# A change to a kernel

A Trainium2 kernel in raw Bass. Each change is traced through the code before it is run; then its result is given, and at the end why.

## The inputs

The reference program's inputs, by name, type and shape:

~~~text
x: float32 [16, 128, 256]
cond_2048: float32 [16, 256]
L0_cond_coupling: float32 [256, 256]
L0_cond_bias: float32 [256]
L0_ffn_W_router: float32 [8, 256]
L0_ffn_W_sgate: float32 [1, 256]
L0_ffn_Ws_gate_up: float32 [256, 1408]
L0_ffn_Ws_down: float32 [704, 256]
L0_ffn_We_gate_up: float32 [8, 256, 352]
L0_ffn_We_down: float32 [8, 176, 256]
~~~

## The kernel

This version passes the check below. Parts that the changes do not touch are left out, as marked.

~~~python
import math
import numpy as np
from contextlib import ExitStack
import concourse.bass as bass
from concourse import mybir
F32 = mybir.dt.float32
F16 = mybir.dt.float16
BF16 = mybir.dt.bfloat16
U32 = mybir.dt.uint32
ALU = mybir.AluOpType
ACT = mybir.ActivationFunctionType
AX = mybir.AxisListType
P = 128
B, T, N = 16, 128, 256
KC = N // P
CB = KC * B
STEPS = 8
BLOCKS = T // STEPS
TOK = STEPS * B
STAGES = 4 * STEPS
E, I_MOE, I_SH = 8, 176, 704
F = E * I_MOE + I_SH
TILES = -(-F // P)
FP = TILES * P
GROUP = 4
UPS = 3
GROUPS = -(-TILES // GROUP)
DT, EPSILON, ALPHA, BETA, CLAMP = 0.01, 0.08, 0.7, 0.8, 20.0
C = [0.5 * DT, 0.5 * DT, DT, DT / 6.0]
SHIFT = ALPHA / BETA
A1 = C[0] * EPSILON
PB = A1 * BETA
PG = A1 * C[0]
W3 = 11184811 / 2.0 ** 25
W1 = 1.0 - 2.0 * W3
P_IN_Q = [1.0 - PB, 2.0 * (1.0 - PB + PB ** 2), (1.0 - 2.0 * PB + 2.0 * PB ** 2 - 2.0 * PB ** 3) / 3.0]
P_NEXT = 1.0 - PB / 3.0 * (6.0 - 6.0 * PB + 4.0 * PB ** 2 - 2.0 * PB ** 3)
Q_NEXT = [PG / 3.0 * x for x in (1.0 - 2.0 * PB + 2.0 * PB ** 2 - 2.0 * PB ** 3, 2.0 - 2.0 * PB + 2.0 * PB ** 2,
# ... lines 39 to 46 left out
SQUARE = [math.sqrt(c / 3.0) for c in C]
LINEAR = [C[0] + 1.0, C[1], C[2], C[3] + W1]
def err(z):
    return float(np.float32(z)) - z
# ... lines 51 to 53 left out
P_LOW, P_HIGH = [C[0] * (c - SHIFT) / Q_NEXT[0] for c in (-CLAMP, CLAMP)]
P_IN_V1 = -P_IN_Q[0] * Q_NEXT[0] / R2_Q1
P_IN_Y3 = -P_IN_Q[1] * Q_NEXT[0]
P_IN_Y4 = -P_IN_Q[2] * Q_NEXT[0] / R4_Q1
UP_AT = [(3, 3), (4, 4), (6, 6), (7, 7), (9, 10), (11, 11), (12, 12), (13, 13), (15, 15), (16, 16), (18, 19),
         (20, 20), (22, 22), (23, 24), (26, 26), (27, 28), (29, 29)]
SILU_AT = [u[1] + 1 for u in UP_AT]
HIDE_AT = [5, 8, 11, 12, 13, 14, 15, 18, 19, 20, 21, 22, 25, 26, 29, 30, 31]
TURN_AT = 13
SPREAD_AT = [14, 17, 21, 25, 30]
COPY_AT = [SPREAD_AT[j // GROUP] + 1 + (j % GROUP) // 2 for j in range(TILES)]
WEIGH_AT = [16, 17, 18, 20, 21, 22, 24, 25, 26, 28, 29, 30, 34, 37, 38, 40, 41]
POOL_AT = {0, 1, 3, 10, 11, 12, *WEIGH_AT}
DOWN_AT = [17, 18, 19, 21, 23, 24, 25, 27, 28, 30, 31, 33, 37, 40, 41, 42, 46]
FINISH_AT = [STAGES + 16, STAGES + 17]
# ... lines 69 to 72 left out
def units(st):
    halves = sum(u.count(st) for u in UP_AT)
    downs = DOWN_AT.count(st) + DOWN_AT.count(st + STAGES) + (st == 0)
    return 6 * halves + 8 * downs + 4 * SPREAD_AT.count(st)
WARM = [min(6, max(0, 11 - units(st))) for st in range(STAGES)]
W_PARTS = 8
W_COLS = KC * 2 * F // W_PARTS
SUM_AT = 7
MOST_AT = SUM_AT + W_PARTS
HI_AT = MOST_AT + 5
LO_AT = ([HI_AT + 1] + [s for s in range(HI_AT + 2, STAGES) for _ in range(2)]
         + [STAGES + s for s in (0, 1, 2, 3, 4, 6, 7, 9, 10, 16, 17, 23, 24)])
assert len(LO_AT) == 2 * TILES and all(s > HI_AT + i // 2 for i, s in enumerate(LO_AT))
W_STEPS = 7
HALF = STEPS // 2
X_FIRST = [15, 16]
X_AT = [1, 3]
SPLIT_FIRST = [2, 5]
SPLIT_NEXT = [17, 18, 19, 20]
SPLIT_AT = [23, 24, 27, 28]
ROUTE_OPS = 8
ROUTE_AT = {2: (1,), 3: (2,), 6: (3,), 7: (4,), 9: (6,), 10: (7,)}
ROUTE_MID = {1: (0,)}
ROUTE_LATE = {7: (5,)}
def program(nc, x, cond, coupling, bias, w_up, w_down, w_route, identity, spread, iota, e_base, out):
    ctx = ExitStack()
    with ctx:
        def sb(name, shape, dt=F32):
            return ctx.enter_context(nc.sbuf_tensor(name, shape, dt))
        def pb(name):
            return ctx.enter_context(nc.psum_tensor(name, [P, 512], F32))
        def sem(name):
            return ctx.enter_context(nc.semaphore(name))
        xs = sb("xs", [P, T, KC, B])
        cf = sb("cf", [P, KC, N])
        bias_s = sb("bias_s", [P, KC])
# ... lines 109 to 111 left out
        ident = sb("ident", [P, P])
# ... lines 113 to 117 left out
        c16 = sb("c16", [P, 2, KC, N], F16)
# ... lines 119 to 122 left out
        ident_u = sb("ident_u", [P, P], BF16)
        bias_c = sb("bias_c", [P, KC])
        most = sb("most", [P, 2])
        w_sum = sb("w_sum", [P, W_PARTS])
        most1 = sb("most1", [1, 2])
        ebits = sb("ebits", [P, 2], U32)
        scale = sb("scale", [P, 2])
        unscale = sb("unscale", [P, 2])
        c_un = sb("c_un", [P, 4])
        q_trace = sb("q_trace", [P, KC, STEPS, B])
        q_raw = sb("q_raw", [P, KC, B])
        q_in = [None] + [sb(f"q{k}", [P, KC, B]) for k in (2, 3, 4)]
        p_first = sb("p_first", [P, KC, B])
        p_now = sb("p_now", [P, KC, B])
        p_sum = sb("p_sum", [P, KC, B])
        th_hi = sb("th_hi", [P, KC, B], F16)
        th_lo = sb("th_lo", [P, KC, B], F16)
        cubic = sb("cubic", [P, KC, B])
        force = sb("force", [P, KC, B])
        v1 = sb("v1", [P, KC, B])
        y3 = sb("y3", [P, KC, B])
        y4 = sb("y4", [P, KC, B])
# ... lines 145 to 154 left out
        which = sb("which", [P, 8], U32)
# ... lines 156 to 171 left out
        route_ps = pb("route_ps")
        up_ps = [pb(f"up_ps{i}") for i in range(UPS)]
        down_ps = pb("down_ps")
        th_ps = pb("th_ps")
        square_ps = pb("square_ps")
        th, square = [ps[:, 0:CB].rearrange("p (m b) -> p m b", m=KC) for ps in (th_ps, square_ps)]
        comb_tp = route_ps[0:96, 64:128].bitcast(BF16)
        in_cf = sem("in_cf")
        in_core = sem("in_core")
        in_const = sem("in_const")
        in_x = sem("in_x")
        in_w = sem("in_w")
        in_wd = sem("in_wd")
        setup_v = sem("setup_v")
        setup_t = sem("setup_t")
        setup_a = sem("setup_a")
        zeroed = sem("zeroed")
        x_biased = sem("x_biased")
        x_split = sem("x_split")
        ident_cast = sem("ident_cast")
        w_summed = sem("w_summed")
        w_scaled = sem("w_scaled")
        w_turned = sem("w_turned")
# ... lines 195 to 217 left out
        silu_ready = sem("silu_ready")
        hidden_ready = sem("hidden_ready")
        weighed = sem("weighed")
        down_ready = sem("down_ready")
        out_ready = sem("out_ready")
        stored = sem("stored")
        SETUP_V = 12
        PARTS = 7
        block = ctx.enter_context(nc.Block())
        def q0_of(i):
            return q_trace[:, :, (i - 1) % STEPS, :]
        def blocks(block_of):
            for b in range(BLOCKS):
                block_of(b)
        def ffn_stages(b, st):
            return [(f, at) for f, at in ((b - 2, st + STAGES), (b - 1, st)) if 0 <= f < BLOCKS]
        def tail_stages():
            return [x for st in range(FINISH_AT[-1] + 1) for x in ffn_stages(BLOCKS, st)]
        @block.sync
        def _(sync):
            sync.dma_start(cf[:], coupling).then_inc(in_cf, 16)
            sync.dma_start(ident[:], identity).then_inc(in_cf, 16)
            sync.dma_start(bias_s[:], bias).then_inc(in_core, 16)
            sync.dma_start(xs[:, 0:STEPS], x[:, 0:STEPS]).then_inc(in_x, 16)
            sync.dma_start(q_raw[:], cond).then_inc(in_core, 16)
            sync.dma_start(q_trace[:, :, STEPS - 1, :], cond).then_inc(in_core, 16)
            sync.dma_start(p_first[:], cond).then_inc(in_core, 16)
            sync.dma_start(wf[:], w_up).then_inc(in_w, 16)
            sync.dma_start(xs[:, STEPS:T], x[:, STEPS:T]).then_inc(in_x, 16)
            sync.dma_start(wr[:], w_route).then_inc(in_const, 16)
            sync.dma_start(iota_s[:], iota).then_inc(in_const, 16)
            sync.dma_start(e_s[:], e_base).then_inc(in_const, 16)
            sync.dma_start(sel[:], spread).then_inc(in_const, 16)
            sync.dma_start(wd[:, 0:TILES - 1, :], w_down[0:(TILES - 1) * P, :].rearrange(
                "(j p) n -> p j n", p=P)).then_inc(in_wd, 16)
            sync.dma_start(wd[0:F % P, TILES - 1, :], w_down[(TILES - 1) * P:F, :]).then_inc(in_wd, 16)
            def store(f):
                sync.wait_ge(out_ready, KC * (f + 1))
                sync.dma_start(out[:, :, bass.ts(f, TOK)], out_s[:]).then_inc(stored, 16)
            for f in range(BLOCKS):
                store(f)
            sync.wait_ge(stored, 16 * BLOCKS)
        w_flat = wf[:].rearrange("p k h f -> p (k h f)")
        hidden_flat = hidden[:].rearrange("p j t -> p (j t)")
        def upper(x, steps):
            return x[:, steps].rearrange("p t m b -> p (t m b)").bitcast(BF16)[:, 1::2]
        def flat(x, steps):
            return x[:, steps].rearrange("p t m b -> p (t m b)")
        def w_tile(j):
            cols = slice(j * P, min(F, (j + 1) * P))
            return (wf[:].rearrange("p k h f -> p (k h) f")[:, :, cols],
                    w16[:, 0].rearrange("p k h f -> p (k h) f")[:, :, cols],
                    w16[:, 1].rearrange("p k h f -> p (k h) f")[:, :, cols])
        @block.scalar
        def _(act):
            act.wait_ge(zeroed, 2)
            nc.scalar.activation(gate_t[:], gate_t[:], ACT.Silu)
            act.wait_ge(in_core, 4 * 16)
            nc.scalar.activation(bias_c[:], bias_s[:], ACT.Copy, bias=-SHIFT, scale=1.0).then_inc(setup_a, 1)
            act.wait_ge(setup_a, 1)
            def bias_x(b, m):
                act.wait_ge(in_x, 32 if b else 16)
                nc.scalar.activation(xb[:, bass.ts(b, STEPS), m, :], xs[:, bass.ts(b, STEPS), m, :],
                                     ACT.Identity, bias=bias_c[:, m:m + 1], scale=1.0).then_inc(x_biased, 1)
            for m in range(KC):
                bias_x(0, m)
            def prepare(n):
                if SUM_AT <= n < SUM_AT + W_PARTS:
                    act.wait_ge(in_w, 16)
                    part = n - SUM_AT
                    if part:
                        act.wait_ge(w_summed, part)
                    nc.scalar.activation(hidden_flat[:, 0:W_COLS], w_flat[:, bass.ts(part, W_COLS)], ACT.Abs,
                                         accum_out=w_sum[:, part:part + 1]).then_inc(w_summed, 1)
                if HI_AT <= n < HI_AT + TILES:
                    act.wait_ge(w_scaled, W_STEPS)
                    w, w_hi, _ = w_tile(n - HI_AT)
                    nc.scalar.mul(w_hi, w, scale[:, 1:2]).then_inc(w_hi_ready, 1)
                b, st = n // STAGES, n % STAGES
                for m, at in enumerate(X_AT if b else X_FIRST):
                    if st == at and b + 1 < BLOCKS:
                        bias_x(b + 1, m)
            def tanh(b, st):
                if st % 4:
                    q = q_in[st % 4]
                else:
                    q = q_raw
                if isinstance(b, int) and b == 0 and st == 0:
                    act.wait_ge(in_core, 4 * 16)
                else:
                    act.wait_ge(q_ready, b * STAGES + st)
                nc.scalar.activation(th_hi[:], q[:], ACT.Tanh).then_inc(hi_ready, 1)
                nc.scalar.activation(th, q[:], ACT.Tanh).then_inc(tanh_ready, 1)
                if st % 4 == 0:
                    t = (b * STAGES + st) // 4
                    if t:
                        act.wait_ge(q_clipped, t)
                    q = q0_of(st // 4)
                else:
                    q = q[:]
                nc.scalar.activation(square, q, ACT.Square, scale=SQUARE[st % 4]).then_inc(squared, 1)
            def ffn(f, st):
                if st == 0:
                    act.wait_ge(q_clipped, (f + 1) * STEPS)
                    if not (isinstance(f, int) and f == 0):
                        act.wait_ge(up_ready, f * TILES)
                    nc.scalar.copy(q_hi[:], q_trace[:].rearrange("p m t b -> p m (t b)")).then_inc(q_split, 1)
                if st == 2:
                    act.wait_ge(routed, f * ROUTE_OPS + 1)
                    nc.scalar.activation(gate_t[:], logit[:, E:E + 1], ACT.Tanh, scale=0.5).then_inc(gate_ready, 1)
                if st == 7:
                    act.wait_ge(routed, f * ROUTE_OPS + 5)
                    nc.scalar.mul(prob[:], best[:, 0:2], share[:, 0:1]).then_inc(prob_ready, 1)
                if st in (11, 12):
                    act.wait_ge(parted, f * PARTS + (3, 5)[st - 11])
                    if st == 11:
                        nc.scalar.copy(comb3[:, 0, 0:E + 1], comb[:]).then_inc(parted, 1)
                    else:
                        nc.scalar.copy(comb3[:, 1, 0:E + 1], comb_r[:]).then_inc(parted, 1)
                if st == TURN_AT + 1:
                    act.wait_ge(turned, f + 1)
                    nc.scalar.copy(comb_t[:], comb_tp).then_inc(turned_copied, 1)
                for j in range(TILES):
                    if SILU_AT[j] == st:
                        act.wait_ge(up_ready, f * TILES + j + 1)
                        if not (isinstance(f, int) and f * TILES + j < 4):
                            act.wait_ge(hidden_ready, f * TILES + j - 3)
                        nc.scalar.activation(act_s[:, j % 4, :], up_ps[(f * TILES + j) % UPS][:, 0:TOK], ACT.Silu,
                                             scale=unscale[:, 1:2]).then_inc(silu_ready, 1)
                    if COPY_AT[j] == st:
                        act.wait_ge(spread_ready, f * GROUPS + j // GROUP + 1)
                        if not (isinstance(f, int) and f == 0):
                            act.wait_ge(weighed, f * TILES + j - TILES + 1)
                        nc.scalar.copy(comb_s[:, j, :], route_ps[:, (j % GROUP) * TOK:(j % GROUP + 1) * TOK]
                                       ).then_inc(comb_copied, 1)
            def one_block(b):
                for st in range(STAGES):
                    tanh(b, st)
                    prepare(b * STAGES + st)
                    for f, at in ffn_stages(b, st):
                        ffn(f, at)
# ... lines 359 to 362 left out
        def _(pe):
            def turn(col):
                return nc.tensor.matmul(route_ps[0:1, 0:P], most[:, col:col + 1], ident[:], start=True, stop=True)
            def widen(col):
                return nc.tensor.matmul(route_ps[:, 0:1], ones[0:1, :], most1[0:1, col:col + 1], start=True,
                                        stop=True)
            pe.wait_ge(in_cf, 2 * 16)
            pe.wait_ge(setup_v, 1)
            turn(0).then_inc(setup_t, 1)
            pe.wait_ge(setup_v, 2)
            widen(0).then_inc(setup_t, 1)
            def prepare(n):
                if n == MOST_AT:
                    pe.wait_ge(w_scaled, 1)
                    turn(1).then_inc(w_turned, 1)
                if n == MOST_AT + 1:
                    pe.wait_ge(w_scaled, 2)
                    widen(1).then_inc(w_turned, 1)
            def couple(b, st):
                n = b * STAGES + st
                if n == 0:
                    pe.wait_ge(setup_v, 10)
                else:
                    pe.wait_ge(q_ready, n)
                if st % (4 * HALF) == 0:
                    pe.wait_ge(x_split, 4 * b + 2 + 2 * (st // (4 * HALF)))
                t = b * STEPS + st // 4
                at = slice(t, t + 1)
                for x, piece in enumerate((upper(xb, at), upper(x_rest, at), flat(x_low, at))):
                    nc.tensor.matmul(coup_ps[:, 0:CB], ident_u[:], piece, start=x == 0, stop=False,
                                     skip_group_check=True)
                if n > STAGES:
                    for _ in range(WARM[st - 1]):
                        nc.tensor.matmul(coup_ps[:, 2 * P:3 * P], c16[:, 0, 0, 0:P], c16[:, 0, 0, 0:P],
                                         start=False, stop=True, skip_group_check=True)
                pe.wait_ge(hi_ready, n + 1)
                for part in range(2):
                    for m in range(KC):
                        for k in range(KC):
                            nc.tensor.matmul(coup_ps[:, m * B:(m + 1) * B], c16[:, part, k, m * P:(m + 1) * P],
                                             th_hi[:, k, :], start=False, stop=False, skip_group_check=True)
                pe.wait_ge(lo_ready, b * STAGES + st + 1)
                for m in range(KC):
                    for k in range(KC):
                        last = nc.tensor.matmul(coup_ps[:, m * B:(m + 1) * B], c16[:, 0, k, m * P:(m + 1) * P],
                                                th_lo[:, k, :], start=False, stop=True, skip_group_check=True)
                last.then_inc(summands, 1)
            def ffn(f, st):
                first_block = isinstance(f, int) and f == 0
                if st == 0:
                    pe.wait_ge(q_clipped, (f + 1) * STEPS)
                    if not first_block:
                        pe.wait_ge(comb_copied, f * TILES)
                    for k in range(KC):
                        last = nc.tensor.matmul(route_ps[:, 0:E + 1], q_trace[:, k, :, :], wr[:, k, :],
                                                start=k == 0, stop=k == KC - 1)
                    last.then_inc(logits_ready, 1)
                if st == TURN_AT:
                    pe.wait_ge(parted, (f + 1) * PARTS)
                    if first_block:
                        pe.wait_ge(ident_cast, 1)
                    nc.tensor.transpose(comb_tp, comb3[:].rearrange("p a b -> p (a b)"), ident_b[:]
                                        ).then_inc(turned, 1)
                for g in range(GROUPS):
                    if SPREAD_AT[g] == st:
                        if g == 0:
                            pe.wait_ge(turned_copied, f + 1)
                        else:
                            pe.wait_ge(comb_copied, f * TILES + g * GROUP)
                        tiles = range(g * GROUP, min(TILES, (g + 1) * GROUP))
                        for j in tiles:
                            last = nc.tensor.matmul(route_ps[:, (j % GROUP) * TOK:(j % GROUP + 1) * TOK],
                                                    sel[:, j * P:(j + 1) * P], comb_t[:], start=True, stop=True)
                        last.then_inc(spread_ready, 1)
                for j in range(TILES):
                    for h in range(2):
                        if UP_AT[j][h] == st:
                            if j == h == 0:
                                pe.wait_ge(q_split, (KC + 1) * (f + 1))
                            if h == 0:
                                if first_block:
                                    pe.wait_ge(w_hi_ready, j + 1)
                                    pe.wait_ge(w_lo_ready, 2 * (j + 1))
                                if not (first_block and j < UPS):
                                    pe.wait_ge(hidden_ready, f * TILES + j - UPS + 1)
                            n = 0
                            for k in range(KC):
                                for part, q in ((0, q_hi), (0, q_lo), (1, q_hi)):
                                    last = nc.tensor.matmul(
                                        up_ps[(f * TILES + j) % UPS][:, h * TOK:(h + 1) * TOK],
                                        w16[:, part, k, h, j * P:(j + 1) * P], q[:, k, :],
                                        start=n == 0, stop=n == 3 * KC - 1)
                                    n += 1
                            if h:
                                last.then_inc(up_ready, 1)
                for j in range(TILES):
                    if DOWN_AT[j] == st:
                        pe.wait_ge(weighed, f * TILES + j + 1)
                        if j == 0 and not first_block:
                            pe.wait_ge(out_ready, KC * f)
                        for m in range(KC):
                            last = nc.tensor.matmul(down_ps[:, m * TOK:(m + 1) * TOK],
                                                    wd[:, j, m * P:(m + 1) * P], hidden[:, j, :],
                                                    start=j == m == 0, stop=j == TILES - 1,
                                                    skip_group_check=True)
                        last.then_inc(down_ready, 1)
            def one_block(b):
                for st in range(STAGES):
                    couple(b, st)
                    prepare(b * STAGES + st)
                    if b == 1 and st == 0:
                        pe.wait_ge(in_wd, 2 * 16)
                        pe.wait_ge(in_const, 4 * 16)
                    for f, at in ffn_stages(b, st)[::-1]:
                        ffn(f, at)
# ... lines 478 to 485 left out
        def _(dve):
            done = [0]
            def step(ins):
                done[0] += 1
                ins.then_inc(setup_v, 1)
                dve.wait_ge(setup_v, done[0])
            nc.vector.memset(w_sum[:], 0.0).then_inc(zeroed, 1)
            nc.vector.memset(gate_t[:], 0.0).then_inc(zeroed, 1)
            nc.vector.memset(ones[:], 1.0)
            nc.vector.memset(comb3[:], 0.0)
            nc.vector.memset(w16[:, :, :, :, F:FP], 0.0)
            nc.vector.memset(wd[(F % P):P, TILES - 1, :], 0.0)
            dve.wait_ge(in_cf, 2 * 16)
            step(nc.vector.tensor_reduce(most[:, 0:1], cf[:], AX.XY, ALU.max, apply_absolute_value=True))
            dve.wait_ge(setup_t, 1)
            step(nc.vector.reduce_max(most1[0:1, 0:1], route_ps[0:1, 0:P], AX.X))
            def power(x, col):
                e = ebits[:, col:col + 1]
                if x == 0:
                    return nc.vector.tensor_copy(most[:, col:col + 1], route_ps[:, 0:1])
                if x == 1:
                    return nc.vector.tensor_scalar(e, most[:, col:col + 1].bitcast(U32), 0x7F800000, None,
                                                   ALU.bitwise_and)
                if x == 2:
                    return nc.vector.tensor_scalar(e, e, float(61 << 23), None, ALU.max)
                if x == 3:
                    return nc.vector.tensor_scalar(scale[:, col:col + 1].bitcast(U32), e, -1.0, float(268 << 23),
                                                   ALU.mult, ALU.add)
                return nc.vector.tensor_scalar(unscale[:, col:col + 1].bitcast(U32), e, float(-(14 << 23)), None,
                                               ALU.add)
            dve.wait_ge(setup_t, 2)
            for x in range(5):
                step(power(x, 0))
            step(nc.vector.tensor_scalar(c16[:, 0], cf[:], scale[:, 0:1], None, ALU.mult))
            step(nc.vector.scalar_tensor_tensor(c16[:, 1], cf[:], scale[:, 0:1], c16[:, 0], ALU.mult,
                                                ALU.subtract))
            step(nc.vector.tensor_scalar(ident_u[:], ident[:], scale[:, 0:1], None, ALU.mult))
            for k in (0, 2, 3):
                last = nc.vector.tensor_scalar(c_un[:, k:k + 1], unscale[:, 0:1], C[k], None, ALU.mult)
            step(last)
            dve.wait_ge(in_core, 4 * 16)
            step(nc.vector.tensor_scalar(p_now[:], p_first[:], SHIFT, C[0] / Q_NEXT[0], ALU.subtract, ALU.mult))
            assert done[0] == SETUP_V
            def split_x(b, part):
                first = b * STEPS + part // 2 * HALF
                steps = slice(first, first + HALF)
                if part % 2 == 0:
                    dve.wait_ge(x_biased, KC * (b + 1))
                    op = nc.vector.scalar_tensor_tensor(flat(x_rest, steps), flat(xb, steps), 1.0,
                                                        upper(xb, steps), ALU.mult, ALU.subtract)
                else:
                    dve.wait_ge(x_split, 4 * b + part)
                    op = nc.vector.scalar_tensor_tensor(flat(x_low, steps), flat(x_rest, steps), 1.0,
                                                        upper(x_rest, steps), ALU.mult, ALU.subtract)
                op.then_inc(x_split, 1)
            split_x(0, 0)
            split_x(0, 1)
            def prepare(n):
                if n == 2:
                    nc.vector.tensor_copy(ident_b[:], ident[:]).then_inc(ident_cast, 1)
                if n == MOST_AT:
                    dve.wait_ge(w_summed, W_PARTS)
                    nc.vector.reduce_sum(most[:, 1:2], w_sum[:], AX.X).then_inc(w_scaled, 1)
                if n == MOST_AT + 1:
                    dve.wait_ge(w_turned, 1)
                    nc.vector.reduce_max(most1[0:1, 1:2], route_ps[0:1, 0:P], AX.X).then_inc(w_scaled, 1)
                if n == MOST_AT + 2:
                    dve.wait_ge(w_turned, 2)
                if MOST_AT + 2 <= n < MOST_AT + 5:
                    for x in ((0, 1), (2, 3), (4,))[n - MOST_AT - 2]:
                        if x:
                            dve.wait_ge(w_scaled, x + 2)
                        power(x, 1).then_inc(w_scaled, 1)
                b, st = n // STAGES, n % STAGES
                if b == 0 and st in SPLIT_FIRST:
                    split_x(0, 2 + SPLIT_FIRST.index(st))
                at = SPLIT_AT if b else SPLIT_NEXT
                if b + 1 < BLOCKS and st in at:
                    split_x(b + 1, at.index(st))
                for i, at in enumerate(LO_AT):
                    if at == n:
                        w, w_hi, w_lo = [x[:, KC * (i % 2):KC * (i % 2 + 1)] for x in w_tile(i // 2)]
                        if i % 2 == 0:
                            dve.wait_ge(w_hi_ready, i // 2 + 1)
                        nc.vector.scalar_tensor_tensor(w_lo, w, scale[:, 1:2], w_hi, ALU.mult, ALU.subtract
                                                       ).then_inc(w_lo_ready, 1)
            def scan_stage(b, st, slot, mid, late):
                i, k = st // 4, st % 4
                n = b * STAGES + st
                t = b * STEPS + i
                q = q_in[k][:] if k else q0_of(i)
                def add(out, q, factor, to):
                    return nc.vector.scalar_tensor_tensor(out, q, factor, to, ALU.mult, ALU.add)
                def add_to_p():
                    add(p_sum[:], q, Q_NEXT[k] / Q_NEXT[0], p_sum[:]).then_inc(p_summed, 1)
                if k == 0 and t:
                    dve.wait_ge(q_ready, n)
                    if i == 1 and b:
                        dve.wait_ge(q_split, (KC + 1) * b)
                    nc.vector.tensor_scalar(q, q_raw[:], CLAMP, -CLAMP, ALU.min, ALU.max).then_inc(q_clipped, 1)
                prepare(n)
                slot()
                if k:
                    dve.wait_ge(q_ready, n)
                if k == 1:
                    add(y3[:], p_now[:], P_IN_Y3, q0_of(i))
                    add_to_p()
                elif k == 2:
                    add_to_p()
                    add(rest3[:], q_in[1][:], R3_Q2, y3[:])
                elif k == 3:
                    add_to_p()
                    add(rest4[:], q_in[2][:], R4_Q3 / R4_Q1, y42[:])
                mid()
                dve.wait_ge(tanh_ready, n + 1)
                nc.vector.tensor_tensor(th_lo[:], th, th_hi[:], ALU.subtract).then_inc(lo_ready, 1)
                dve.wait_ge(squared, n + 1)
                nc.vector.scalar_tensor_tensor(cubic[:], square, LINEAR[k], q, ALU.subtract, ALU.mult
                                               ).then_inc(cubed, 1)
                if k == 0:
                    add(p_sum[:], p_now[:], P_NEXT, q)
                elif k == 1:
                    add(y4[:], p_now[:], P_IN_Y4, q0_of(i))
                elif k == 2:
                    add(y42[:], q_in[1][:], R4_Q2 / R4_Q1, y4[:])
                else:
                    dve.wait_ge(p_summed, t * 3 + 3)
                    nc.vector.tensor_scalar(p_now[:], p_sum[:], P_HIGH, P_LOW, ALU.min, ALU.max)
                dve.wait_ge(cubed, n + 1)
                rest, factor = ((p_now, -Q_NEXT[0]), (v1, R2_Q1), (rest3, 1.0), (rest4, R4_Q1))[k]
                nc.vector.scalar_tensor_tensor(force[:], rest[:], factor, cubic[:], ALU.mult, ALU.subtract
                                               ).then_inc(summands, 1)
                late()
                if k == 0:
                    add(v1[:], p_now[:], P_IN_V1, q)
                dve.wait_ge(summands, 2 * (n + 1))
                nc.vector.scalar_tensor_tensor(
                    q_raw[:] if k == 3 else q_in[k + 1][:], coup_ps[:, 0:CB].rearrange("p (m b) -> p m b", m=KC),
                    c_un[:, (0, 0, 2, 3)[k]:(0, 0, 2, 3)[k] + 1], force[:], ALU.mult, ALU.add
                ).then_inc(q_ready, 1)
            def route(f, r):
                if r:
# ... lines 628 to 653 left out
            def finish_chunk(f, m):
                dve.wait_ge(down_ready, TILES * (f + 1))
                if f:
                    dve.wait_ge(stored, 16 * f)
                nc.vector.tensor_tensor(
                    out_s[:, m, :].rearrange("p (t b) -> p t b", t=STEPS),
                    down_ps[:, m * TOK:(m + 1) * TOK].rearrange("p (t b) -> p t b", t=STEPS),
                    xs[:, bass.ts(f, STEPS), m, :], ALU.add).then_inc(out_ready, 1)
            def ffn(f, st):
                for r in ROUTE_AT.get(st, ()):
                    route(f, r)
                for j in range(TILES):
                    if HIDE_AT[j] == st:
                        dve.wait_ge(silu_ready, f * TILES + j + 1)
                        if f:
                            dve.wait_ge(down_ready, f * TILES + j - TILES + 1)
                        nc.vector.tensor_tensor(hidden[:, j, :], act_s[:, j % 4, :],
                                                up_ps[(f * TILES + j) % UPS][:, TOK:2 * TOK], ALU.mult
                                                ).then_inc(hidden_ready, 1)
                if st in FINISH_AT:
                    finish_chunk(f, FINISH_AT.index(st))
            def ffn_mid(f, st):
                for r in ROUTE_MID.get(st, ()):
                    route(f, r)
            def ffn_late(f, st):
                for r in ROUTE_LATE.get(st, ()):
                    route(f, r)
            def one_block(b):
                for st in range(STAGES):
                    def slot(st=st):
                        for f, at in ffn_stages(b, st):
                            ffn(f, at)
                    def mid(st=st):
                        for f, at in ffn_stages(b, st):
                            ffn_mid(f, at)
                    def late(st=st):
                        for f, at in ffn_stages(b, st):
                            ffn_late(f, at)
                    scan_stage(b, st, slot, mid, late)
            blocks(one_block)
            dve.wait_ge(q_ready, BLOCKS * STAGES)
            nc.vector.tensor_scalar(q_trace[:, :, STEPS - 1, :], q_raw[:], CLAMP, -CLAMP, ALU.min, ALU.max
                                    ).then_inc(q_clipped, 1)
            for f, at in tail_stages():
                ffn(f, at)
                ffn_mid(f, at)
                ffn_late(f, at)
        @block.gpsimd
        def _(pool):
            pool.wait_ge(setup_v, SETUP_V)
            def ffn(f, st):
                if st < KC:
                    pool.wait_ge(q_split, (KC + 1) * f + 1)
                    nc.gpsimd.tensor_tensor(q_lo[:, st], q_trace[:, st].rearrange("p t b -> p (t b)"), q_hi[:, st],
                                            ALU.subtract).then_inc(q_split, 1)
                if st == 3:
                    pool.wait_ge(routed, f * ROUTE_OPS + 3)
                    if f == 0:
                        pool.wait_ge(in_const, 4 * 16)
                    nc.gpsimd.tensor_tensor(expo[:], e_s[:], shifted[:], ALU.pow).then_inc(exp_ready, 1)
                if st == 10:
                    pool.wait_ge(routed, (f + 1) * ROUTE_OPS)
                    pool.wait_ge(gate_ready, f + 1)
                    nc.gpsimd.tensor_tensor(comb[:, 0:E], first[:], second[:], ALU.add).then_inc(parted, 1)
                    nc.gpsimd.tensor_scalar(comb[:, E:E + 1], gate_t[:], 0.5, 0.5, ALU.mult, ALU.add
                                            ).then_inc(parted, 1)
                    pool.wait_ge(parted, f * PARTS + 2)
                    nc.gpsimd.tensor_scalar(comb[:], comb[:], unscale[:, 1:2], None, ALU.mult).then_inc(parted, 1)
                if st == 11:
                    pool.wait_ge(parted, f * PARTS + 4)
                    nc.gpsimd.tensor_tensor(comb_r[:], comb[:], comb3[:, 0, 0:E + 1], ALU.subtract
                                            ).then_inc(parted, 1)
                if st == 12:
                    pool.wait_ge(parted, f * PARTS + 6)
                    nc.gpsimd.tensor_tensor(comb3[:, 2, 0:E + 1], comb_r[:], comb3[:, 1, 0:E + 1],
                                            ALU.subtract).then_inc(parted, 1)
                for j in range(TILES):
                    if WEIGH_AT[j] == st:
                        pool.wait_ge(hidden_ready, f * TILES + j + 1)
                        pool.wait_ge(comb_copied, f * TILES + j + 1)
                        nc.gpsimd.tensor_tensor(hidden[:, j, :], hidden[:, j, :], comb_s[:, j, :], ALU.mult
                                                ).then_inc(weighed, 1)
            def one_block(b):
                for st in range(STAGES):
                    for f, at in ffn_stages(b, st):
                        if at in POOL_AT:
                            pool.wait_ge(summands, 2 * (b * STAGES + st + 1))
                            ffn(f, at)
            blocks(one_block)
            for f, at in tail_stages():
                ffn(f, at)
def kernel(x, cond_2048, L0_cond_coupling, L0_cond_bias, L0_ffn_W_router, L0_ffn_W_sgate,
# ... lines 746 to 750 left out
    def features_first(w):
        w = np.asarray(w)
        return np.ascontiguousarray(w.reshape(KC, P, *w.shape[1:]).swapaxes(0, 1))
# ... lines 754 to 763 left out
    arrays = {
# ... lines 765 to 773 left out
        "iota": np.tile(np.arange(E, dtype=np.float32), (P, 1)),
# ... lines 775 to 777 left out
    args = {n: nc.dram_tensor(f"in_{n}", a.shape, mybir.dt.from_np(a.dtype), kind="ExternalInput").ap()
            for n, a in arrays.items()}
    out = nc.dram_tensor("out_0", (P, KC, T * B), F32, kind="ExternalOutput").ap()
# ... lines 781 to 785 left out
~~~

## The check

Each version is built for the chip and then run in the instruction-level simulator with its race detector on. The run must end, and the outputs must be finite and agree with the reference within bounds. A version can fail by a data race, a semaphore race, a deadlock, NaN or inf, wrong values, a read of memory that it has not written, or a refusal by the build. The simulator fills memory that was never written with NaN and refuses most reads of bytes that still belong to an earlier tile. The race detector takes semaphore waits and drains, with what follows from them, as order. Queue order serves between TensorE's matmuls and transposes, except in the row-tile case below; on another engine it does not order a compute instruction's write after an earlier compute instruction's read, whatever the distance. It also counts as data races, when nothing orders them, two engines on one PSUM bank and 32-partition quadrant, reads included; two matmuls from different row tiles of one tiling mode into one bank and quadrant; and two Pool instructions in which different Q7 cores both read or both write the same 16 partitions, the cores being counted from each operand's start partition. A wait on an engine's compute instruction covers its earlier compute instructions. Most reads of SBUF or PSUM bytes last written under another tensor's name are refused, padding included.

## Change 1, to the kernel above

~~~diff
--- before.py
+++ after.py
@@ -79,17 +79,18 @@
 W_COLS = KC * 2 * F // W_PARTS
 SUM_AT = 7
 MOST_AT = SUM_AT + W_PARTS
-HI_AT = MOST_AT + 5
-LO_AT = ([HI_AT + 1] + [s for s in range(HI_AT + 2, STAGES) for _ in range(2)]
-         + [STAGES + s for s in (0, 1, 2, 3, 4, 6, 7, 9, 10, 16, 17, 23, 24)])
+HI_AT = MOST_AT + 4
+LO_AT = ([s for s in range(HI_AT + 1, HI_AT + 5)] + [s for s in range(HI_AT + 5, STAGES) for _ in range(2)]
+         + [STAGES + s for s in (0, 1, 2, 3, 4, 6, 7, 9, 10, 16, 17, 23, 24, 27)])
 assert len(LO_AT) == 2 * TILES and all(s > HI_AT + i // 2 for i, s in enumerate(LO_AT))
-W_STEPS = 7
+W_STEPS = 5
 HALF = STEPS // 2
 X_FIRST = [15, 16]
 X_AT = [1, 3]
 SPLIT_FIRST = [2, 5]
 SPLIT_NEXT = [17, 18, 19, 20]
-SPLIT_AT = [23, 24, 27, 28]
+SPLIT_AT = [24, 28]
+SPLIT_LAST = [0, 4]
 ROUTE_OPS = 8
 ROUTE_AT = {2: (1,), 3: (2,), 6: (3,), 7: (4,), 9: (6,), 10: (7,)}
 ROUTE_MID = {1: (0,)}
@@ -132,7 +133,6 @@
         q_trace = sb("q_trace", [P, KC, STEPS, B])
         q_raw = sb("q_raw", [P, KC, B])
         q_in = [None] + [sb(f"q{k}", [P, KC, B]) for k in (2, 3, 4)]
-        p_first = sb("p_first", [P, KC, B])
         p_now = sb("p_now", [P, KC, B])
         p_sum = sb("p_sum", [P, KC, B])
         th_hi = sb("th_hi", [P, KC, B], F16)
@@ -177,6 +177,7 @@
         th, square = [ps[:, 0:CB].rearrange("p (m b) -> p m b", m=KC) for ps in (th_ps, square_ps)]
         comb_tp = route_ps[0:96, 64:128].bitcast(BF16)
         in_cf = sem("in_cf")
+        in_ident = sem("in_ident")
         in_core = sem("in_core")
         in_const = sem("in_const")
         in_x = sem("in_x")
@@ -185,6 +186,8 @@
         setup_v = sem("setup_v")
         setup_t = sem("setup_t")
         setup_a = sem("setup_a")
+        unit_cast = sem("unit_cast")
+        c_un_ready = sem("c_un_ready")
         zeroed = sem("zeroed")
         x_biased = sem("x_biased")
         x_split = sem("x_split")
@@ -221,7 +224,7 @@
         down_ready = sem("down_ready")
         out_ready = sem("out_ready")
         stored = sem("stored")
-        SETUP_V = 12
+        SETUP_V = 7
         PARTS = 7
         block = ctx.enter_context(nc.Block())
         def q0_of(i):
@@ -236,12 +239,8 @@
         @block.sync
         def _(sync):
             sync.dma_start(cf[:], coupling).then_inc(in_cf, 16)
-            sync.dma_start(ident[:], identity).then_inc(in_cf, 16)
-            sync.dma_start(bias_s[:], bias).then_inc(in_core, 16)
+            sync.dma_start(ident[:], identity).then_inc(in_ident, 16)
             sync.dma_start(xs[:, 0:STEPS], x[:, 0:STEPS]).then_inc(in_x, 16)
-            sync.dma_start(q_raw[:], cond).then_inc(in_core, 16)
-            sync.dma_start(q_trace[:, :, STEPS - 1, :], cond).then_inc(in_core, 16)
-            sync.dma_start(p_first[:], cond).then_inc(in_core, 16)
             sync.dma_start(wf[:], w_up).then_inc(in_w, 16)
             sync.dma_start(xs[:, STEPS:T], x[:, STEPS:T]).then_inc(in_x, 16)
             sync.dma_start(wr[:], w_route).then_inc(in_const, 16)
@@ -270,18 +269,22 @@
                     w16[:, 1].rearrange("p k h f -> p (k h) f")[:, :, cols])
         @block.scalar
         def _(act):
+            act.dma_start(q_raw[:], cond).then_inc(in_core, 16)
+            act.dma_start(bias_s[:], bias).then_inc(in_core, 16)
             act.wait_ge(zeroed, 2)
             nc.scalar.activation(gate_t[:], gate_t[:], ACT.Silu)
-            act.wait_ge(in_core, 4 * 16)
-            nc.scalar.activation(bias_c[:], bias_s[:], ACT.Copy, bias=-SHIFT, scale=1.0).then_inc(setup_a, 1)
-            act.wait_ge(setup_a, 1)
             def bias_x(b, m):
                 act.wait_ge(in_x, 32 if b else 16)
                 nc.scalar.activation(xb[:, bass.ts(b, STEPS), m, :], xs[:, bass.ts(b, STEPS), m, :],
                                      ACT.Identity, bias=bias_c[:, m:m + 1], scale=1.0).then_inc(x_biased, 1)
-            for m in range(KC):
-                bias_x(0, m)
             def prepare(n):
+                if n == 0:
+                    nc.scalar.activation(bias_c[:], bias_s[:], ACT.Copy, bias=-SHIFT, scale=1.0).then_inc(setup_a, 1)
+                    act.wait_ge(setup_a, 1)
+                    for m in range(KC):
+                        bias_x(0, m)
+                    act.wait_ge(setup_v, 4)
+                    nc.scalar.mul(ident_u[:], ident[:], scale[:, 0:1]).then_inc(unit_cast, 1)
                 if SUM_AT <= n < SUM_AT + W_PARTS:
                     act.wait_ge(in_w, 16)
                     part = n - SUM_AT
@@ -303,7 +306,7 @@
                 else:
                     q = q_raw
                 if isinstance(b, int) and b == 0 and st == 0:
-                    act.wait_ge(in_core, 4 * 16)
+                    act.wait_ge(in_core, 2 * 16)
                 else:
                     act.wait_ge(q_ready, b * STAGES + st)
                 nc.scalar.activation(th_hi[:], q[:], ACT.Tanh).then_inc(hi_ready, 1)
@@ -312,7 +315,7 @@
                     t = (b * STAGES + st) // 4
                     if t:
                         act.wait_ge(q_clipped, t)
-                    q = q0_of(st // 4)
+                    q = q0_of(st // 4) if t else q_raw[:]
                 else:
                     q = q[:]
                 nc.scalar.activation(square, q, ACT.Square, scale=SQUARE[st % 4]).then_inc(squared, 1)
@@ -366,7 +369,7 @@
             def widen(col):
                 return nc.tensor.matmul(route_ps[:, 0:1], ones[0:1, :], most1[0:1, col:col + 1], start=True,
                                         stop=True)
-            pe.wait_ge(in_cf, 2 * 16)
+            pe.wait_ge(in_ident, 16)
             pe.wait_ge(setup_v, 1)
             turn(0).then_inc(setup_t, 1)
             pe.wait_ge(setup_v, 2)
@@ -381,7 +384,8 @@
             def couple(b, st):
                 n = b * STAGES + st
                 if n == 0:
-                    pe.wait_ge(setup_v, 10)
+                    pe.wait_ge(setup_v, SETUP_V)
+                    pe.wait_ge(unit_cast, 1)
                 else:
                     pe.wait_ge(q_ready, n)
                 if st % (4 * HALF) == 0:
@@ -417,6 +421,12 @@
                         last = nc.tensor.matmul(route_ps[:, 0:E + 1], q_trace[:, k, :, :], wr[:, k, :],
                                                 start=k == 0, stop=k == KC - 1)
                     last.then_inc(logits_ready, 1)
+                if st == 2:
+                    if not first_block:
+                        pe.wait_ge(hidden_ready, f * TILES - UPS + 1)
+                    for _ in range(6):
+                        nc.tensor.matmul(up_ps[f * TILES % UPS][:, 0:P], c16[:, 0, 0, 0:P], c16[:, 0, 0, 0:P],
+                                         start=True, stop=True)
                 if st == TURN_AT:
                     pe.wait_ge(parted, (f + 1) * PARTS)
                     if first_block:
@@ -495,37 +505,12 @@
             nc.vector.memset(comb3[:], 0.0)
             nc.vector.memset(w16[:, :, :, :, F:FP], 0.0)
             nc.vector.memset(wd[(F % P):P, TILES - 1, :], 0.0)
-            dve.wait_ge(in_cf, 2 * 16)
+            dve.wait_ge(in_cf, 16)
             step(nc.vector.tensor_reduce(most[:, 0:1], cf[:], AX.XY, ALU.max, apply_absolute_value=True))
+            dve.wait_ge(in_core, 2 * 16)
+            nc.vector.tensor_scalar(p_now[:], q_raw[:], SHIFT, C[0] / Q_NEXT[0], ALU.subtract, ALU.mult)
             dve.wait_ge(setup_t, 1)
             step(nc.vector.reduce_max(most1[0:1, 0:1], route_ps[0:1, 0:P], AX.X))
-            def power(x, col):
-                e = ebits[:, col:col + 1]
-                if x == 0:
-                    return nc.vector.tensor_copy(most[:, col:col + 1], route_ps[:, 0:1])
-                if x == 1:
-                    return nc.vector.tensor_scalar(e, most[:, col:col + 1].bitcast(U32), 0x7F800000, None,
-                                                   ALU.bitwise_and)
-                if x == 2:
-                    return nc.vector.tensor_scalar(e, e, float(61 << 23), None, ALU.max)
-                if x == 3:
-                    return nc.vector.tensor_scalar(scale[:, col:col + 1].bitcast(U32), e, -1.0, float(268 << 23),
-                                                   ALU.mult, ALU.add)
-                return nc.vector.tensor_scalar(unscale[:, col:col + 1].bitcast(U32), e, float(-(14 << 23)), None,
-                                               ALU.add)
-            dve.wait_ge(setup_t, 2)
-            for x in range(5):
-                step(power(x, 0))
-            step(nc.vector.tensor_scalar(c16[:, 0], cf[:], scale[:, 0:1], None, ALU.mult))
-            step(nc.vector.scalar_tensor_tensor(c16[:, 1], cf[:], scale[:, 0:1], c16[:, 0], ALU.mult,
-                                                ALU.subtract))
-            step(nc.vector.tensor_scalar(ident_u[:], ident[:], scale[:, 0:1], None, ALU.mult))
-            for k in (0, 2, 3):
-                last = nc.vector.tensor_scalar(c_un[:, k:k + 1], unscale[:, 0:1], C[k], None, ALU.mult)
-            step(last)
-            dve.wait_ge(in_core, 4 * 16)
-            step(nc.vector.tensor_scalar(p_now[:], p_first[:], SHIFT, C[0] / Q_NEXT[0], ALU.subtract, ALU.mult))
-            assert done[0] == SETUP_V
             def split_x(b, part):
                 first = b * STEPS + part // 2 * HALF
                 steps = slice(first, first + HALF)
@@ -538,10 +523,28 @@
                     op = nc.vector.scalar_tensor_tensor(flat(x_low, steps), flat(x_rest, steps), 1.0,
                                                         upper(x_rest, steps), ALU.mult, ALU.subtract)
                 op.then_inc(x_split, 1)
+            def power(x, col):
+                e = ebits[:, col:col + 1]
+                bits = scale[:, col:col + 1].bitcast(U32)
+                if x == 0:
+                    return nc.vector.tensor_scalar(e, route_ps[:, 0:1].bitcast(U32), 0x7F800000, 0x7F800000,
+                                                   ALU.bitwise_and, ALU.bitwise_xor)
+                if x == 1:
+                    return nc.vector.tensor_scalar(bits, e, float(13 << 23), float(207 << 23), ALU.add, ALU.min)
+                return nc.vector.tensor_scalar(unscale[:, col:col + 1].bitcast(U32), bits, -1.0, float(254 << 23),
+                                               ALU.mult, ALU.add)
+            dve.wait_ge(setup_t, 2)
+            for x in range(3):
+                step(power(x, 0))
+            step(nc.vector.tensor_scalar(c16[:, 0], cf[:], scale[:, 0:1], None, ALU.mult))
+            step(nc.vector.scalar_tensor_tensor(c16[:, 1], cf[:], scale[:, 0:1], c16[:, 0], ALU.mult,
+                                                ALU.subtract))
+            assert done[0] == SETUP_V
             split_x(0, 0)
             split_x(0, 1)
             def prepare(n):
                 if n == 2:
+                    dve.wait_ge(in_ident, 16)
                     nc.vector.tensor_copy(ident_b[:], ident[:]).then_inc(ident_cast, 1)
                 if n == MOST_AT:
                     dve.wait_ge(w_summed, W_PARTS)
@@ -551,8 +554,8 @@
                     nc.vector.reduce_max(most1[0:1, 1:2], route_ps[0:1, 0:P], AX.X).then_inc(w_scaled, 1)
                 if n == MOST_AT + 2:
                     dve.wait_ge(w_turned, 2)
-                if MOST_AT + 2 <= n < MOST_AT + 5:
-                    for x in ((0, 1), (2, 3), (4,))[n - MOST_AT - 2]:
+                if MOST_AT + 2 <= n < MOST_AT + 4:
+                    for x in ((0, 1), (2,))[n - MOST_AT - 2]:
                         if x:
                             dve.wait_ge(w_scaled, x + 2)
                         power(x, 1).then_inc(w_scaled, 1)
@@ -562,6 +565,8 @@
                 at = SPLIT_AT if b else SPLIT_NEXT
                 if b + 1 < BLOCKS and st in at:
                     split_x(b + 1, at.index(st))
+                if b > 1 and st in SPLIT_LAST:
+                    split_x(b, 2 + SPLIT_LAST.index(st))
                 for i, at in enumerate(LO_AT):
                     if at == n:
                         w, w_hi, w_lo = [x[:, KC * (i % 2):KC * (i % 2 + 1)] for x in w_tile(i // 2)]
@@ -573,7 +578,8 @@
                 i, k = st // 4, st % 4
                 n = b * STAGES + st
                 t = b * STEPS + i
-                q = q_in[k][:] if k else q0_of(i)
+                q0 = q0_of(i) if t else q_raw[:]
+                q = q_in[k][:] if k else q0
                 def add(out, q, factor, to):
                     return nc.vector.scalar_tensor_tensor(out, q, factor, to, ALU.mult, ALU.add)
                 def add_to_p():
@@ -588,7 +594,7 @@
                 if k:
                     dve.wait_ge(q_ready, n)
                 if k == 1:
-                    add(y3[:], p_now[:], P_IN_Y3, q0_of(i))
+                    add(y3[:], p_now[:], P_IN_Y3, q0)
                     add_to_p()
                 elif k == 2:
                     add_to_p()
@@ -605,7 +611,7 @@
                 if k == 0:
                     add(p_sum[:], p_now[:], P_NEXT, q)
                 elif k == 1:
-                    add(y4[:], p_now[:], P_IN_Y4, q0_of(i))
+                    add(y4[:], p_now[:], P_IN_Y4, q0)
                 elif k == 2:
                     add(y42[:], q_in[1][:], R4_Q2 / R4_Q1, y4[:])
                 else:
@@ -618,6 +624,8 @@
                 late()
                 if k == 0:
                     add(v1[:], p_now[:], P_IN_V1, q)
+                if n == 0:
+                    dve.wait_ge(c_un_ready, 3)
                 dve.wait_ge(summands, 2 * (n + 1))
                 nc.vector.scalar_tensor_tensor(
                     q_raw[:] if k == 3 else q_in[k + 1][:], coup_ps[:, 0:CB].rearrange("p (m b) -> p m b", m=KC),
@@ -700,7 +708,10 @@
                 ffn_late(f, at)
         @block.gpsimd
         def _(pool):
-            pool.wait_ge(setup_v, SETUP_V)
+            pool.wait_ge(setup_v, 5)
+            for k in (0, 2, 3):
+                nc.gpsimd.tensor_scalar(c_un[:, k:k + 1], unscale[:, 0:1], C[k], None, ALU.mult
+                                        ).then_inc(c_un_ready, 1)
             def ffn(f, st):
                 if st < KC:
                     pool.wait_ge(q_split, (KC + 1) * f + 1)
~~~

### Trace

1. The diff, in order.
- HI_AT moves to MOST_AT+4, LO_AT is rebuilt and W_STEPS becomes 5.
- SPLIT_AT is shortened and SPLIT_LAST added.
- `p_first` is removed. Semaphores `in_ident`, `unit_cast`, `c_un_ready` are new. SETUP_V becomes 7.
- Sync drops the bias/cond loads. ACT loads `q_raw` and `bias_s` on `in_core`.
- ACT moves the `bias_c` and `bias_x(0, m)` work into `prepare(0)` and casts `ident_u` there.
- At t = 0, `q_raw` replaces slot 7 of `q_trace`.
- PE waits change. Six filler matmuls go to an `up_ps` bank at `st == 2`.
- DVE setup is reordered and `power` becomes three operations.
- Pool computes `c_un` after `setup_v` 5.

2. Constants. HI_AT = 7+8+4 = 19. LO_AT has 20..23 (4 entries), 24..31 twice (16) and a tail of 14, making 34 = 2*17. The assert: i=0 gives 20>19, i=3 gives 23>20, i=4 gives 24>21, i=19 gives 31>28, i=20 gives 32>29. It holds, and later tail entries only have more slack or equal steps.

3. Are low parts ready for PE? `pe.wait_ge(w_lo_ready, 2 * (j + 1))` at n = 32+UP_AT. Tile 0 is done by n=21, used at 35. Tile 15 has i=30,31 at 49 and 55, used at 59. Tile 16 has i=32,33 at 56 and 59, used at 61. DVE waits `w_hi_ready` i//2+1, and ACT gives tile j at n=19+j, an earlier stage. No cycle arises.

4. `w_scaled`: reduce_sum 1, reduce_max 2, power 0 gives 3, power 1 waits 3 and gives 4, power 2 waits 4 and gives 5. ACT waits 5 at n=19, while DVE finishes at n=18. Consistent.

5. Arithmetic of `power`. and/xor gives (255-E)<<23. Adding 13<<23 gives (268-E)<<23, and min with 207<<23 equals the old max(E,61). Unscale is 254-(268-E) = E-14, as before. All are multiples of 2^23 with at most nine significant bits, so exact in the fp32 ALU. Both operations of x=0 are bitwise, so raw-bit mode serves; the Trainium skill's VectorE operand page says immediates are then raw patterns. The PSUM input is a single 4-byte operand and outputs are SBUF.

6. `setup_v`: cf reduce 1, reduce_max 2, power 3, 4, 5, `c16[:, 0]` 6, `c16[:, 1]` 7. The assert meets SETUP_V=7. `p_now` has no increment, but it precedes reduce_max, whose `setup_v` 2 wait covers it before the first read of `p_now`. Its `q_raw` is covered by `in_core` 32, the sum of exactly two DMAs.

7. Who orders `ident`? PE waits `in_ident` 16. ACT reads `ident` after `setup_v` 4, which follows `setup_t` 1, which PE issued after `in_ident`: ordered transitively. `scale[:, 0:1]` is written at step 4 exactly. DVE's `ident_b` copy has its own `in_ident` wait. PE reads `ident_u` after `unit_cast` 1.

8. Can setup deadlock? ACT at n=0 runs its tanh and square on `in_core` alone, then `setup_a`, `in_x` 16, `setup_v` 4. DVE reaches 4 using only the loads and PE's `turn` and `widen`, and waits `x_biased` 2 only after 7. ACT posts `x_biased` before its `setup_v` wait. PE `couple(0, 0)` needs 7, `unit_cast` and `x_split` 2. All are reachable. `in_x` keeps its two DMAs on one sync queue with the same 16/32 waits; the first of them is now issued third instead of fourth, and no new issuer shares the semaphore.

9. `c_un`: Pool waits `setup_v` 5, where `unscale[:, 0:1]` is written. Three SBUF writes to columns 0, 2, 3 raise `c_un_ready` to 3. DVE waits 3 at n=0 before its first read, and later reads follow it. Start partitions are all 0, so each core keeps its own partitions. Does lowering Pool's wait from 12 expose later work? Its next actions wait `summands` and `q_split`, which follow DVE's setup.

10. Slot 7 of `q_trace` is no longer loaded. At t=0, ACT's Square, DVE's cubic, `p_sum`, `y3`, `y4` and `v1` all take `q_raw` through `q0`. Slot 7 is first written by the clip at t=8, and `ffn(0, 0)` waits `q_clipped` 8. Slot 0 is written at t=1. `q_raw` is rewritten at n=3, after DVE waited `squared` 4 and `cubed` 4, covering ACT's reads and its own. No NaN read is left.

11. Split counts. Setup 2, block 0 stages 2 and 5 make 4, stages 17..20 make 8. Block 1 stages 24, 28 make 10. PE at block 2 stage 0 waits 4*2+2 = 10. Block 2 stages 0, 4 make 12, and stage 16 waits 12. Part 1 waits 9 and part 3 waits 11, both the immediately preceding value. Block 14 prepares parts 0, 1 of block 15; block 15 does its own 2, 3, ending at 64. `b > 1` spares block 1, which had all four. `x_rest` and `x_low` are indexed by absolute step, and the late halves are steps 4..7 while PE reads 0..3: disjoint bytes.

12. Fillers in `up_ps[f * TILES % UPS]`. For f=0 no other engine has used bank 0. For f=1 bank 17%3 = 2 was last tile 14's, and the wait is `hidden_ready` 15, which counts tile 14. That DVE product followed `silu_ready`, so both readers are finished. For f=15 the bank is 255%3 = 0, last held by tile 252, wait 253. Tile 14 is hidden at stage 29 of the earlier block, so stage 2 cannot hang. It is the same condition tile 0 waits on at stage 3. Tile 0's real matmul has `start=n == 0` and overwrites, so the filler value disappears; c16 entries are fp16 finite, and their products stay finite in fp32.

13. Remaining moved reads: `bias_s` is read by ACT after `tanh`'s `in_core` 32. `bias_c` is followed by `setup_a`. The `most` column is no longer overwritten by DVE, which removes an access. `route_ps` is next written by PE at n=15 after `w_scaled` 1, behind DVE's setup read. The left-out parts of `route` and of the `blocks` tails touch none of the changed names in any printed line.

14. Weighing: no step left a fault. The riskiest new access is the filler write into a bank read by ACT and DVE, closed by `pe.wait_ge(hidden_ready, f * TILES - UPS + 1)`. Next is the `ident` read on ACT, closed through `setup_v` 4. The forecast is a pass.

Verdict before the run: it passes the check (chance of passing: 90 in 100).

### Result

The version failed with a semaphore race.

~~~text
SemaphoreRace: Activation (I-109) waits for semaphore $104 in_x >= 16, which can be met by SP (I-54) (incremented it to 16) and also by SP (I-56) (incremented it to 32): on hardware the wait may pass after either.
~~~

## Trying a fix

The message says that an Activation wait for `in_x` >= 16 can be met by SP's I-54 or I-56. These are the loads of `xs[:, 0:STEPS]` and `xs[:, STEPS:T]`, third and fifth in SP's list; the wait is that of `bias_x(0, m)`. Each load may spread over several DMA engines, across which nothing is ordered, so early counts of I-56 can fill in for missing ones of I-54. Step 8 took one queue for order. Before, ACT first waited `in_core` 4*16, three of whose loads stood behind the first `xs` load; moving `bias` and `cond` to ACT's queue removed that, which likely set it off. The repair can give each load its own count. A second semaphore does so without stalling SP. `in_core`, `in_const` and `in_wd` are awaited whole.

~~~diff
--- before.py
+++ after.py
@@ -182,4 +182,5 @@
         in_const = sem("in_const")
         in_x = sem("in_x")
+        in_x_rest = sem("in_x_rest")
         in_w = sem("in_w")
         in_wd = sem("in_wd")
@@ -243,5 +244,5 @@
             sync.dma_start(xs[:, 0:STEPS], x[:, 0:STEPS]).then_inc(in_x, 16)
             sync.dma_start(wf[:], w_up).then_inc(in_w, 16)
-            sync.dma_start(xs[:, STEPS:T], x[:, STEPS:T]).then_inc(in_x, 16)
+            sync.dma_start(xs[:, STEPS:T], x[:, STEPS:T]).then_inc(in_x_rest, 16)
             sync.dma_start(wr[:], w_route).then_inc(in_const, 16)
             sync.dma_start(iota_s[:], iota).then_inc(in_const, 16)
@@ -275,5 +276,5 @@
             nc.scalar.activation(gate_t[:], gate_t[:], ACT.Silu)
             def bias_x(b, m):
-                act.wait_ge(in_x, 32 if b else 16)
+                act.wait_ge(in_x_rest if b else in_x, 16)
                 nc.scalar.activation(xb[:, bass.ts(b, STEPS), m, :], xs[:, bass.ts(b, STEPS), m, :],
                                      ACT.Identity, bias=bias_c[:, m:m + 1], scale=1.0).then_inc(x_biased, 1)
~~~

Each `xs` load now has a semaphore that nothing else raises, and 16 means that this load has landed. Block 0 reads only the first eight steps and later blocks only the rest, so each wait covers its bytes. DVE's reads of `xs` follow through `x_biased`. One semaphore is added to the total. A left-out wait on `in_x` 32 would hang, which is unlikely; a second fault hidden by this early stop is the larger risk. Chance of passing: 85 in 100.

The patched version passed the check.

The pass confirms that a count for each `xs` load removes the reported race and that no left-out line needed `in_x` 32, which the forecast could only guess. It does not show what settled the wait before the change; the patched version was not run on a chip. The patch cures the fault: each wait now counts one load's full 16. It costs one semaphore, adds no wait and gives up no part of the change.

## Why change 1 failed

A wait for at least a count is safe from an uncounted increment when that increment is ordered after the wait or after the increments that were counted; that of I-56 is ordered after neither. The Trainium skill's DMA page says likewise that two in-flight DMAs sharing one semaphore can fill a count before the first has landed. A chip could then bias stale `xs` bytes. Before the change, `act.wait_ge(in_core, 4 * 16)` likely settled the first load already. On a chip that order has support too: a DMA engine's semaphore write lands after that engine's earlier writes, and 128-partition tiles use all 16 engines.

The trace in hindsight. Step 8 went wrong. It noted "`in_x` keeps its two DMAs on one sync queue with the same 16/32 waits" and closed because "no new issuer shares the semaphore". It assumed that unchanged lines keep their ordering. The "no step left a fault" of step 14 rests on it and is false too.

Listing what the old `act.wait_ge(in_core, 4 * 16)` implied, beyond the loads it counted, would have shown what the new wait of 2*16 on ACT's own loads no longer says. Step 6 checked `in_core` 32 as the sum of exactly two DMAs, but no step asked which increments can meet 16 on `in_x`.

Step 13 looked at "moved reads" and missed the `xs` read inside `bias_x`. The recounts in steps 2, 3, 11 and 12 hold.

To carry over. When a change moves DMAs to another issuing engine or drops a wait on them, recheck every partial-count wait on a semaphore shared by several unwaited DMAs. The removed wait may have been what ordered the first of those DMAs.
